# A change to a kernel

A Trainium2 kernel in raw Bass. Each change is traced through the code before it is run; then its result is given, and at the end why.

## The inputs

From the reference program:

~~~python
kernel_name = 'mk_xattn_ffn_d1_seqx_r4_383a61'
~~~

The reference program's inputs, by name, type and shape:

~~~text
x: float32 [1, 2048, 256]
ctx_768: float32 [1, 1601, 192]
mask_BxS2_bk0: bool [1, 1601]
L0_xattn_ln_x_g: float32 [192]
L0_xattn_ln_x_b: float32 [192]
L0_xattn_ln_l_g: float32 [256]
L0_xattn_ln_l_b: float32 [256]
L0_xattn_qn_g: float32 [64]
L0_xattn_kn_g: float32 [64]
L0_xattn_Wq: float32 [256, 256]
L0_xattn_Wkv: float32 [512, 192]
L0_xattn_Wlkv: float32 [512, 256]
L0_xattn_Wo: float32 [256, 256]
L0_xattn_bo: float32 [256]
L0_ffn_router_w: float32 [8, 256]
L0_ffn_w13: float32 [8, 256, 1024]
L0_ffn_w2: float32 [8, 512, 256]
~~~

## The kernel

This version passes the check below. Parts that the changes do not touch are left out, as marked.

~~~python
import concourse.bass as bass
from concourse import mybir
from contextlib import ExitStack
F32 = mybir.dt.float32
F32R = mybir.dt.float32r
I32 = mybir.dt.int32
U32 = mybir.dt.uint32
U8 = mybir.dt.uint8
ALU = mybir.AluOpType
ACT = mybir.ActivationFunctionType
AX = mybir.AxisListType.X
P = 128
TOK, DIM = 2048, 256
CTX, CIN = 1601, 192
H, D = 4, 64
E, I = 8, 512
NT = TOK // P
NC = -(-CTX // P)
NK = NC + NT
KEYS = NK * P
# ... lines 21 to 26 stand in the diff
NM = QB * NG
ROWS = 2 * TOK
BLK = P
NBLK = (ROWS - E) // BLK + E
EW = (DIM // P) * 2 * I + (I // P) * DIM
WC = 512
# ... lines 33 to 36 left out
class Step:
    def __init__(self, i, off):
        self.i, self.off = i, off
# ... lines 40 to 43 left out
    def half(self):
# ... lines 45 to 48 left out
    def back(self, k):
        return Step(self.i, self.off - k)
def run_steps(eng, lo, hi, body):
    if (hi - lo) % 2 or hi - lo < 4 or lo < 5:
        body(Step(None, lo))
        if hi - lo > 1:
            run_steps(eng, lo + 1, hi, body)
        return
    with eng.Fori(0, (hi - lo) // 2) as i:
        body(Step(i, lo))
        body(Step(i, lo + 1))
# ... lines 60 to 65 stand in the diff
        return at.enter_context(nc.sbuf_tensor(name, shape, dt))
    def bank(name, n=1, at=stack):
        return at.enter_context(nc.psum_tensor(name, [P, n, 512], F32))
    with stack:
        names = {}
        def sem(name):
            if name not in names:
                names[name] = stack.enter_context(nc.semaphore(name))
            return names[name]
        ident = sb("ident", [P, P])
# ... lines 76 to 84 left out
        pro = ExitStack()
        ctxt = sb("ctxt", [P, NC, CIN], at=pro)
# ... lines 87 to 92 stand in the diff
        hTe = sb("hTe", [P, 2, I // P, P], F32R)
        ysb = sb("ysb", [P, 2, DIM])
# ... lines 95 to 103 stand in the diff
        wc = sb("wc", [P, 2, 2 * DIM], at=t0)
        xT = sb("xT", [P, 2, 2, P], at=t0)
        m_u8 = sb("m_u8", [P, NC], U8, at=t0)
# ... lines 107 to 113 stand in the diff
        ss = sb("ss", [P, 2 * H], at=t0)
# ... lines 115 to 129 stand in the diff
        t1.close()
        top.close()
        t2 = ExitStack()
# ... lines 133 to 135 left out
        ost = sb("ost", [P, 2, DIM], at=t2)
# ... lines 137 to 181 left out
        W = sb("W", [P, E, 2, EW], F32R)
        ph = ExitStack()
        bX = [bank(f"bX{i}", at=ph) for i in range(2)]
        bA = [bank(f"bA{i}", at=ph) for i in range(2)]
        bV = [bank(f"bV{i}", at=ph) for i in range(2)]
        bK = bank("bK", at=ph)
        bSq = bank("bSq", at=ph)
        ph.close()
        bS = [bank(f"bS{i}", 2, at=ph) for i in range(2)]
        bM = bank("bM", 2, at=ph)
        bPV = bank("bPV", at=ph)
        bT = bank("bT", at=ph)
# ... lines 194 to 203 left out
        bH = bank("bH", at=ph)
# ... lines 205 to 223 stand in the diff
                if ch < n13:
                    k, c = divmod(ch * WC, 2 * I)
                    return w13[e, k * P:(k + 1) * P, c:c + WC]
                k = (ch - n13) * WC // DIM
                return w2[e, k * P:(k + WC // DIM) * P, :].rearrange("(k p) n -> p k n", p=P)
            def load(e, ch):
# ... lines 230 to 232 left out
                sp.dma_start(dst, src(e, ch)).then_inc(sem(f"raw{ch % 2}"), 16)
            load(0, 0)
# ... lines 235 to 243 stand in the diff
                    load(e + (ch + 2) // NCH, (ch + 2) % NCH)
            for ch in range(NCH):
# ... lines 246 to 254 stand in the diff
            xt = x.rearrange("(t p) d -> t p d", p=P)
            ot = out[0:TOK, :].rearrange("(t p) d -> t p d", p=P)
            xlt = xln_d.rearrange("(t p) d -> t p d", p=P)
            def load_x(s):
                sp.dma_start(xin[:, s.par, :], xt[s.v, :, :]).then_inc(sem(f"xin{s.par}"), 16)
# ... lines 260 to 288 left out
        def _(pool):
            def held():
                pool.sem_inc(sem("pool_held"), 1)
            pool.memset(ident[:], 0.0).then_inc(sem("id0"), 1)
            pool.memset(ctxt[:, NC - 1, :], 0.0).then_inc(sem("ctx_pad"), 1)
            pool.memset(mcol[:], 0.0).then_inc(sem("mc0"), 1)
            pool.wait_ge(sem("id0"), 1)
# ... lines 296 to 305 stand in the diff
                        pool.wait_ge(sem("kT_mm"), t.v - 1)
                    pool.wait_ge(sem("mcol"), 1)
                    held()
                    pool.tensor_copy(knat[:, t.par, :, D + 1], mcol[:, bass.ds(t.v, 1)].to_broadcast([P, H]))\
                        .then_inc(sem("kmask"), 1)
# ... lines 311 to 327 stand in the diff
                n = NCH * i + ch
                half = NCH // 2 * i + ch // 2
                pool.wait_ge(sem(f"raw{ch % 2}"), 16 * half + 16)
                return n, half
            def split_body(i, ch, first):
                n, half = split(i, ch)
                if not first:
                    pool.wait_ge(sem(f"wst{ch % 2}"), 32 * half)
# ... lines 336 to 349 stand in the diff
            pool.iota(iot_i[:], pattern=[[1, P]], base=0, channel_multiplier=0).then_inc(sem("iota"), 1)
# ... lines 351 to 394 left out
        def _(act):
# ... lines 396 to 405 left out
            act.dma_start(m_u8[:, 0:NC - 1], mask[0:(NC - 1) * P].rearrange("(t p) -> p t", p=P),
# ... lines 407 to 448 stand in the diff
                act.copy(Q1[D:2 * D, par, :], bT[0:D, 0, :]).then_inc(sem("q1h"), 1)
# ... lines 450 to 471 stand in the diff
                    if not (s.i is None and s.off < 2):
# ... lines 473 to 514 left out
        def _(dve):
            link_n = [0]
            def link(ins):
                link_n[0] += 1
                ins.then_inc(sem("link"), 1)
                dve.wait_ge(sem("link"), link_n[0])
            dve.memset(eps[:], LN_EPS).then_inc(sem("eps"), 1)
            dve.wait_ge(sem("m_in"), 32)
            dve.wait_ge(sem("mc0"), 1)
            NF = NC - 1
            link(dve.tensor_scalar(mcol[:, 0:NF], m_u8[:, 0:NF], -1.0, BIG, ALU.add, ALU.mult))
            link(dve.memset(mcol[:, NF:NC], -BIG))
            dve.tensor_scalar(mcol[0:CTX - NF * P, NF:NC], m_u8[0:CTX - NF * P, NF:NC], -1.0, BIG, ALU.add, ALU.mult)\
                .then_inc(sem("mcol"), 1)
# ... lines 529 to 558 stand in the diff
                        dve.wait_ge(sem("v_mm"), s.v - 1)
                    for k in range(2):
                        r = P if (k == 0 or a == 'l') else CIN - P
                        g0 = 0 if a == 'c' else 4
# ... lines 563 to 608 stand in the diff
            link(dve.tensor_tensor(va[:, L], rsd[:, L], rsd[:, L], ALU.mult))
            dve.tensor_tensor(va[:, L], va[:, L], mvs[:, L, 1], ALU.mult).then_inc(sem("v2"), 1)
# ... lines 611 to 628 stand in the diff
                dve.tensor_tensor(Q1[0:D, par, :], bT[0:D, 0, :], Q2[0:D, par, :].bitcast(F32), ALU.subtract)\
                    .then_inc(sem("q_lo"), 1)
            def piece(v, k):
                i, g = divmod(k, NG)
                w = min(PIECE, KEYS - g * PIECE)
                dve.wait_ge(sem("m_mm"), NM * v + k + 1)
                if w > 512:
                    src = bM[:, :, :].rearrange("p b c -> p (b c)")[:, 0:w]
                else:
                    src = bM[:, 0, 0:w]
                dve.tensor_reduce(mpart[:, i, g:g + 1], src, AX, ALU.max).then_inc(sem("m_red"), 1)
            def maxima(v):
                dve.wait_ge(sem("m_red"), NM * v + NM)
# ... lines 642 to 678 stand in the diff
                    if not (t.i is None and t.off < 2):
                        dve.wait_ge(sem(f"ox{t.par}"), 16 * t.half)
                        dve.wait_ge(sem(f"ol{t.par}"), 16 * t.half)
# ... lines 682 to 816 left out
            for lo, hi, a in FFN_SEGMENTS:
                run_steps(dve, lo, hi, lambda s, a=a: ffn(s, *a))
# ... lines 819 to 825 stand in the diff
                        r = P if (k == 0 or a == 'l') else CIN - P
                        last = pe.transpose(bX[s.par][0:r, 0, k * P:(k + 1) * P],
                                            xn[:, s.par, k * P:k * P + r], ident[:])
                    last.then_inc(sem("xT_mm"), 1)
                if b:
# ... lines 831 to 870 stand in the diff
                pe.wait_ge(sem("qst"), v + 1)
                if not isinstance(v, int) or v:
                    pe.wait_ge(sem("c_row"), v)
# ... lines 874 to 880 stand in the diff
                if not (isinstance(v, int) and v == 0 and k == 0):
                    pe.wait_ge(sem("m_red"), NM * v + k)
# ... lines 883 to 950 stand in the diff
                if a:
                    pe.wait_ge(sem("ost"), s.v + 1)
                    for k in range(2):
                        last = pe.transpose(bFT[s.par][:, 0, k * P:(k + 1) * P], ost[:, s.par, k * P:(k + 1) * P],
                                            ident[:])
                    last.then_inc(sem("oT_mm"), 1)
                if b:
# ... lines 958 to 961 left out
                    for k in range(2):
                        last = pe.matmul(bFY[t.par][:, 0, 0:DIM], oT[:, t.par, k, :], wot[:, k, :],
# ... lines 964 to 1003 left out
            def ffn(s, x_, g, h):
# ... lines 1005 to 1025 left out
                if g:
                    for k in range(2):
                        last = three(bU[t.par][:, 0, :], xTe[:, t.par, 0, k, :], xTe[:, t.par, 1, k, :], W, eg,
                                     k * 2 * I + I, I, k == 0, k == 1)
                    last.then_inc(sem("u_mm"), 1)
                if x_:
# ... lines 1032 to 1034 left out
                    for k in range(2):
                        last = pe.transpose(bXe[:, 0, k * P:(k + 1) * P], xg[:, s.par, k * P:(k + 1) * P], ident[:])
                    last.then_inc(sem("xTe_mm"), 1)
                if h:
# ... lines 1039 to 1041 left out
                    for k in range(I // P):
                        last = three(bY[:, 0, 0:DIM], hTe[:, 0, k, :], hTe[:, 1, k, :], W, eh,
                                     2 * 2 * I + k * DIM, DIM, k == 0, k == I // P - 1)
# ... lines 1045 to 1050 stand in the diff
    import numpy as np
# ... lines 1052 to 1071 left out
~~~

## The check

Each version is built for the chip and then run in the instruction-level simulator with its race detector on. The run must end, and the outputs must be finite and agree with the reference within bounds. A version can fail by a data race, a semaphore race, a deadlock, NaN or inf, wrong values, a read of memory that it has not written, or a refusal by the build. The simulator fills memory that was never written with NaN and refuses most reads of bytes that still belong to an earlier tile. The race detector takes semaphore waits and drains, with what follows from them, as order. Queue order serves between TensorE's matmuls and transposes, except in the row-tile case below; on another engine it does not order a compute instruction's write after an earlier compute instruction's read, whatever the distance. It also counts as data races, when nothing orders them, two engines on one PSUM bank and 32-partition quadrant, reads included; two matmuls from different row tiles of one tiling mode into one bank and quadrant; and two Pool instructions in which different Q7 cores both read or both write the same 16 partitions, the cores being counted from each operand's start partition. A wait on an engine's compute instruction covers its earlier compute instructions. Most reads of SBUF or PSUM bytes last written under another tensor's name are refused, padding included.

## Change 1, to the kernel above

~~~diff
--- before.py
+++ after.py
@@ -21,6 +21,7 @@
 A = D + 2
 QB = 4
 NB = NT // QB
+VW = 2 * D + 1
 NP = (NK + 1) // 2
 PIECE = 1024
 NG = -(-KEYS // PIECE)
@@ -60,6 +61,7 @@
 def build(nc, x, ctx_in, mask, ln_x_g, ln_x_b, ln_l_g, ln_l_b, qn_g, kn_g, w_lat, w_ctx, wo_t, bo,
           router_t, w13, w2, out):
     xln_d = nc.dram_tensor("xln_d", [TOK, DIM], F32, kind="Internal").ap()
+    v_d = nc.dram_tensor("v_d", [H, P, NK, VW], F32, kind="Internal").ap()
     wsp_d = nc.dram_tensor("wsp_d", [E, P, 2, EW], F32, kind="Internal").ap()
     stack = ExitStack()
     def sb(name, shape, dt=F32, at=stack):
@@ -87,6 +89,8 @@
         knat = sb("knat", [P, 2, H, A], at=pro)
         xn = sb("xn", [P, 2, DIM], at=pro)
         pro.close()
+        Ph = sb("Ph", [P, 2, 2, QB * P], F32R, at=pro)
+        pro.close()
         xg = sb("xg", [P, 2, DIM])
         xTe = sb("xTe", [P, 2, 2, 2, P], F32R)
         hs = sb("hs", [P, I])
@@ -95,9 +99,8 @@
         big = ExitStack()
         S1 = sb("S1", [P, H, KEYS], F32R, at=big)
         S2 = sb("S2", [P, H, KEYS], F32R, at=big)
-        qnat = sb("qnat", [P, NT, H, A], at=big)
+        qnat = sb("qnat", [P, QB + H * NT, A], at=big)
         top = ExitStack()
-        V = sb("V", [P, NK, H, D + 1], at=top)
         t0 = ExitStack()
         xall = sb("xall", [P, NT, DIM], at=t0)
         wl = sb("wl", [P, 2, 3 * DIM], at=t0)
@@ -107,7 +110,7 @@
         gq = sb("gq", [P, 2, D], at=t0)
         gs = sb("gs", [P, D], at=t0)
         mvs = sb("mvs", [P, NK, 2], at=t0)
-        st6 = sb("st6", [P, 2, 6], at=t0)
+        st6 = sb("st6", [P, NK, 6], at=t0)
         rsd = sb("rsd", [P, NK], at=t0)
         sda = sb("sda", [P, NK], at=t0)
         va = sb("va", [P, NK], at=t0)
@@ -115,15 +118,20 @@
         nrm = sb("nrm", [P, 2 * H], at=t0)
         rn0 = sb("rn0", [P, 2 * H], at=t0)
         rn = sb("rn", [P, 2 * H], at=t0)
+        Vs = sb("Vs", [P, 2, H, VW], F32R, at=t0)
         t0.close()
         t1 = ExitStack()
+        V = sb("V", [P, 2, NK, VW], F32R, at=t1)
         Q1 = sb("Q1", [P, 2, QB * P], F32R, at=t1)
         Q2 = sb("Q2", [P, 2, QB * P], F32R, at=t1)
-        PT = sb("PT", [P, 2, 2, QB * P], at=t1)
+        part = ExitStack()
+        PT = sb("PT", [P, 2, 2, QB * P], at=part)
+        part.close()
+        Pl = sb("Pl", [P, 2, 2, QB * P], F32R, at=t1)
         qst = sb("qst", [P, QB, A], at=t1)
         wraw = sb("wraw", [P, 2, WC], at=t1)
         whi = sb("whi", [P, 2, WC], F32R, at=t1)
-        wlo = sb("wlo", [P, 2, WC], F32R, at=t1)
+        oT_a = sb("oT_a", [P, QB * P], at=t1)
         mpart = sb("mpart", [P, QB, NG], at=t1)
         cmax = sb("cmax", [P, QB], at=t1)
         orec = sb("orec", [P, QB], at=t1)
@@ -205,19 +213,33 @@
         bY = bank("bY", at=ph)
         ph.close()
         block = stack.enter_context(nc.Block())
+        q_by_head = qnat[:, QB:, :].rearrange("p (h t) a -> p h t a", t=NT)
         def heads(ap, lo=0, n=D):
             return ap.rearrange("p (h d) -> p h d", h=ap.shape[1] // n)
         @block.sync
         def _(sp):
-            sp.dma_start(ctxt[:, 0:NC - 1, :], ctx_in[0:(NC - 1) * P, :].rearrange("(t p) d -> p t d", p=P))\
-                .then_inc(sem("ctx_in"), 16)
+            for n, (lo, hi) in enumerate(CTX_LOADS):
+                sp.dma_start(ctxt[:, lo:hi, :], ctx_in[lo * P:hi * P, :].rearrange("(t p) d -> p t d", p=P))\
+                    .then_inc(sem(f"ctx_in{n}"), 16)
             sp.wait_ge(sem("ctx_pad"), 1)
             sp.dma_start(ctxt[0:CTX - (NC - 1) * P, NC - 1, :], ctx_in[(NC - 1) * P:CTX, :])\
-                .then_inc(sem("ctx_in2"), 16)
+                .then_inc(sem("ctx_in_l"), 16)
             sp.dma_start(xall[:], x.rearrange("(t p) d -> p t d", p=P)).then_inc(sem("x_in"), 16)
             sp.dma_start(wl[:], w_lat.rearrange("(k p) n -> p k n", p=P)).then_inc(sem("wl_in"), 16)
+            def v_store(s):
+                sp.wait_ge(sem("v_lo"), s.v + 1)
+                sp.dma_start(v_d[:, :, s.v, :].rearrange("h p c -> p h c"), Vs[:, s.par, :, :].bitcast(F32))\
+                    .then_inc(sem(f"v_st{s.par}"), 16)
+            run_steps(sp, 0, NK, v_store)
+            def v_load(h):
+                sp.dma_start(V[:, h % 2, :, :].bitcast(F32), v_d[h]).then_inc(sem(f"v_in{h % 2}"), 16)
+            for j in range(2):
+                sp.wait_ge(sem(f"v_st{j}"), (NK + 1 - j) // 2 * 16)
             sp.wait_ge(sem("klo"), NK)
             sp.wait_ge(sem("s1"), NK)
+            sp.wait_ge(sem("q_s"), NT)
+            v_load(0)
+            v_load(1)
             NCH = EW // WC
             def src(e, ch):
                 n13 = (DIM // P) * 2 * I // WC
@@ -235,9 +257,9 @@
             load(0, 1)
             def store(e, i, ch):
                 sp.wait_ge(sem("wsplit"), NCH * i + ch + 1)
-                for part, buf in enumerate((whi, wlo)):
-                    sp.dma_start(wsp_d[e, :, part, ch * WC:(ch + 1) * WC], buf[:, ch % 2, :].bitcast(F32))\
-                        .then_inc(sem(f"wst{ch % 2}"), 16)
+                for part, buf in enumerate((whi[:, ch % 2, :].bitcast(F32), wraw[:, ch % 2, :])):
+                    sp.dma_start(wsp_d[e, :, part, ch * WC:(ch + 1) * WC], buf).then_inc(sem(f"wst{ch % 2}"), 16)
+                sp.wait_ge(sem(f"wst{ch % 2}"), 32 * (NCH // 2 * i + ch // 2) + 32)
             with sp.Fori(0, E - 1) as e:
                 for ch in range(NCH):
                     store(e, e, ch)
@@ -246,9 +268,10 @@
                 store(E - 1, E - 1, ch)
                 if ch + 2 < NCH:
                     load(E - 1, ch + 2)
-            for j in range(2):
-                sp.wait_ge(sem(f"wst{j}"), E * NCH // 2 * 32)
-            sp.wait_ge(sem("o_ev"), 4 * NB)
+            for h in range(2, H):
+                sp.wait_ge(sem("pv"), 2 + NP * NB * (h - 1))
+                v_load(h)
+            sp.wait_ge(sem("o_ev"), UNITS + 1)
             sp.dma_start(bob[:], bo.partition_broadcast(P)).then_inc(sem("c_bo"), 16)
             sp.dma_start(wot[:], wo_t.rearrange("(k p) n -> p k n", p=P)).then_inc(sem("c_wo"), 16)
             sp.dma_start(rt[:], router_t.rearrange("(k p) n -> p k n", p=P)).then_inc(sem("c_rt"), 16)
@@ -296,10 +319,13 @@
             pool.affine_select(out=ident[:], in_=ident[:], compare_op=ALU.not_equal, fill=1.0, base=0,
                                pattern=[[-1, P]], channel_multiplier=1).then_inc(sem("ident"), 1)
             pool.memset(knat[:, :, :, D:D + 1], -1.0).then_inc(sem("kn0"), 1)
-            pool.memset(qnat[:, :, :, D:D + 1], 0.0).then_inc(sem("qn0"), 1)
-            pool.memset(qnat[:, :, :, D + 1:D + 2], 1.0).then_inc(sem("qn0"), 1)
-            pool.memset(V[:, :, :, D:D + 1], 1.0).then_inc(sem("v1"), 1)
-            def pro(s, mk, qs, s1):
+            pool.memset(xT[CIN - P:P, :, 1, :], 0.0).then_inc(sem("xT0"), 1)
+            pool.memset(wc[CIN - P:P, 1, :], 0.0).then_inc(sem("wc0"), 1)
+            pool.memset(Vs[:, :, :, D:D + 1].bitcast(F32), 1.0).then_inc(sem("v1"), 1)
+            pool.memset(S2[D:P, :, :].bitcast(F32), 0.0).then_inc(sem("s20"), 1)
+            pool.memset(qnat[:, :, D:D + 1], 0.0).then_inc(sem("qn0"), 1)
+            pool.memset(qnat[:, :, D + 1:D + 2], 1.0).then_inc(sem("qn0"), 1)
+            def pro(s, mk, qs):
                 if mk:
                     t = s.back(1)
                     if not (t.i is None and t.off < 2):
@@ -311,17 +337,10 @@
                 if qs:
                     t = s.back(1 + NC)
                     pool.wait_ge(sem("q_n"), t.v + 1)
-                    pool.tensor_tensor(qnat[:, t.v, :, 0:D], qnat[:, t.v, :, 0:D],
+                    pool.tensor_tensor(q_by_head[:, :, t.v, 0:D], q_by_head[:, :, t.v, 0:D],
                                        gs[:].unsqueeze(1).to_broadcast([P, H, D]), ALU.mult)\
                         .then_inc(sem("q_s"), 1)
-                if s1:
-                    t = s.back(2)
-                    pool.wait_ge(sem("s2"), t.v + 1)
-                    held()
-                    pool.tensor_copy(S1[0:D, :, bass.ds(t.v * P, P)], S2[0:D, :, bass.ds(t.v * P, P)])\
-                        .then_inc(sem("s1"), 1)
-            for lo, hi, a in ((1, 2, (1, 0, 0)), (2, NC + 1, (1, 0, 1)), (NC + 1, NK + 1, (1, 1, 1)),
-                              (NK + 1, NK + 2, (0, 0, 1))):
+            for lo, hi, a in ((1, NC + 1, (1, 0)), (NC + 1, NK + 1, (1, 1))):
                 run_steps(pool, lo, hi, lambda s, a=a: pro(s, *a))
             NCH = EW // WC
             def split(i, ch):
@@ -336,14 +355,14 @@
                 held()
                 pool.tensor_copy(whi[:, ch % 2, :], wraw[:, ch % 2, :]).then_inc(sem("whi"), 1)
                 pool.wait_ge(sem("whi"), n + 1)
-                pool.tensor_tensor(wlo[:, ch % 2, :], wraw[:, ch % 2, :], whi[:, ch % 2, :].bitcast(F32),
+                pool.tensor_tensor(wraw[:, ch % 2, :].bitcast(F32R), wraw[:, ch % 2, :], whi[:, ch % 2, :].bitcast(F32),
                                    ALU.subtract).then_inc(sem("wsplit"), 1)
             for ch in range(NCH):
                 split_body(0, ch, ch < 2)
             with pool.Fori(1, E) as e:
                 for ch in range(NCH):
                     split_body(e, ch, False)
-            pool.wait_ge(sem("o_ev"), 4 * NB)
+            pool.wait_ge(sem("o_ev"), UNITS + 1)
             pool.wait_ge(sem("wst0"), E * NCH // 2 * 32)
             pool.wait_ge(sem("wst1"), E * NCH // 2 * 32)
             pool.memset(zrow[:], 0.0).then_inc(sem("zrow"), 1)
@@ -407,42 +426,50 @@
                           allow_slow_non_contiguous=True).then_inc(sem("m_in"), 16)
             act.dma_start(m_u8[0:CTX - (NC - 1) * P, NC - 1:NC],
                           mask[(NC - 1) * P:CTX].rearrange("(p a) -> p a", a=1)).then_inc(sem("m_in"), 16)
-            act.wait_ge(sem("st_c"), NC)
+            act.wait_ge(sem("bn"), NC)
             act.activation(sda[:, 0:NC], mvs[:, 0:NC, 1], ACT.Sqrt, bias=eps[:, 0:1]).then_inc(sem("sd_c"), 1)
             def pro(s, b, c):
                 if b:
-                    t = s.back(1)
-                    first = t.i is None and t.off == 0
+                    t = s.back(2)
+                    lo = 0 if b == 'l' else DIM
                     act.wait_ge(sem("qk_mm"), t.v + 1)
-                    if not first:
+                    if not (t.i is None and t.off < 1):
                         act.wait_ge(sem("ss"), t.v)
-                    lo = 0 if b == 'l' else DIM
                     act.activation(bSq[:, 0, lo:2 * DIM], bA[t.par][:, 0, lo:2 * DIM], ACT.Square)\
                         .then_inc(sem("sq"), 1)
+                kT = bK[0:A, 0, :].rearrange("p (h c) -> p h c", h=H)
+                if c:
+                    c_ = s.back(3)
+                    act.wait_ge(sem("kT_mm"), c_.v + 1)
+                    act.copy(S2[0:A, :, bass.ds(c_.v * P, P)], kT).then_inc(sem("s2"), 1)
+                if b:
                     act.wait_ge(sem("v_mm"), t.v + 1)
-                    act.copy(V[:, t.v, :, 0:D], heads(bV[t.par][:, 0, 0:DIM])).then_inc(sem("vcopy"), 1)
+                    if not (t.i is None and t.off < 2):
+                        act.wait_ge(sem(f"v_st{t.par}"), 16 * t.half)
+                    act.copy(Vs[:, t.par, :, 0:D], heads(bV[t.par][:, 0, 0:DIM])).then_inc(sem("v_hi"), 1)
+                    lo = 0 if b == 'l' else H
                     act.wait_ge(sem("ss"), t.v + 1)
-                    lo = 0 if b == 'l' else H
                     act.activation(nrm[:, lo:2 * H], ss[:, lo:2 * H], ACT.Sqrt, scale=1.0 / D)\
                         .then_inc(sem("nrm"), 1)
                 if c:
-                    t = s.back(2)
-                    act.wait_ge(sem("kT_mm"), t.v + 1)
-                    act.copy(S2[0:A, :, bass.ds(t.v * P, P)],
-                             bK[0:A, 0, :].rearrange("p (h c) -> p h c", h=H)).then_inc(sem("s2"), 1)
+                    act.copy(S1[0:D, :, bass.ds(c_.v * P, P)], kT[0:D]).then_inc(sem("s1"), 1)
             def lat_sd():
-                act.wait_ge(sem("st_l"), NT)
+                act.wait_ge(sem("bn"), NK)
                 act.activation(sda[:, NC:NK], mvs[:, NC:NK, 1], ACT.Sqrt, bias=eps[:, 0:1]).then_inc(sem("sd_l"), 1)
                 act.wait_ge(sem("v2"), 1)
                 act.activation(sda[:, NC:NK], va[:, NC:NK], ACT.Sqrt, bias=eps[:, 0:1]).then_inc(sem("sd_l"), 1)
-            for lo, hi, a in ((1, 2, ('c', 0)), (2, NC - 1, ('c', 1))):
-                run_steps(act, lo, hi, lambda s, a=a: pro(s, *a))
+            act.wait_ge(sem("v1"), 1)
+            act.wait_ge(sem("s20"), 1)
+            run_steps(act, 2, 3, lambda s: pro(s, 'c', 0))
+            run_steps(act, 3, LAT_AT + 2, lambda s: pro(s, 'c', 1))
             lat_sd()
-            for lo, hi, a in ((NC - 1, NC + 1, ('c', 1)), (NC + 1, NK + 1, ('l', 1)), (NK + 1, NK + 2, (0, 1))):
+            for lo, hi, a in ((LAT_AT + 2, NC + 2, ('c', 1)), (NC + 2, NK + 2, ('l', 1)), (NK + 2, NK + 3, (0, 1))):
                 run_steps(act, lo, hi, lambda s, a=a: pro(s, *a))
             act.sem_inc(sem("exp"), 2)
             act.wait_ge(sem("klo"), NK)
+            act.wait_ge(sem("q_s"), NT)
             act.wait_ge(sem("q1w"), 1)
+            act.wait_ge(sem("q20"), 1)
             def q_evac(v, par):
                 act.wait_ge(sem("qT_mm"), v + 1)
                 act.copy(Q2[0:A, par, :], bT[0:A, 0, :]).then_inc(sem("q2"), 1)
@@ -450,22 +477,28 @@
             def c_row(v, par):
                 act.wait_ge(sem("cT_mm"), v + 1)
                 act.copy(Q2[D:D + 1, par, :], bT[0:1, 0, :]).then_inc(sem("c_row"), 1)
+            def unit(u, j):
+                for p in range(NP):
+                    g = NP * u + p
+                    w = 2 if 2 * p + 1 < NK else 1
+                    sl = (NP * j + p) % 2
+                    act.wait_ge(sem("s_mm"), g + 1)
+                    act.wait_ge(sem("pv"), g + 1)
+                    act.activation(PT[:, sl, 0:w, :], bS[sl][:, 0:w, :], ACT.Exp).then_inc(sem("exp"), 1)
+                    act.wait_ge(sem("exp"), g + 3)
+                    act.copy(Ph[:, sl, 0:w, :], PT[:, sl, 0:w, :]).then_inc(sem("p_hi"), 1)
+                    if p == 0:
+                        q_evac(u + 1, (j + 1) % 2)
+                c_row(u + 1, (j + 1) % 2)
+                act.wait_ge(sem("pv"), NP * (u + 1) + 2)
+                act.wait_ge(sem("oT_a"), u + 1)
+                act.copy(oT_a[0:D + 1, :], bPV[0:D + 1, 0, :]).then_inc(sem("o_cp"), 1)
             q_evac(0, 0)
             c_row(0, 0)
-            with act.Fori(0, NB) as n:
-                for h in range(H):
-                    u = H * n + h
-                    for p in range(NP):
-                        g = NP * u + p
-                        w = 2 if 2 * p + 1 < NK else 1
-                        act.wait_ge(sem("s_mm"), g + 1)
-                        act.wait_ge(sem("pv"), g + 1)
-                        sl = (NP * h + p) % 2
-                        act.activation(PT[:, sl, 0:w, :], bS[sl][:, 0:w, :], ACT.Exp).then_inc(sem("exp"), 1)
-                        if p == 1:
-                            q_evac(u + 1, (h + 1) % 2)
-                        if p == NP - 2:
-                            c_row(u + 1, (h + 1) % 2)
+            for h in range(H):
+                with act.Fori(0, NB // 2) as i:
+                    for j in range(2):
+                        unit(NB * h + 2 * i + j, j)
             def fin(s, a, b, c):
                 if a:
                     act.wait_ge(sem("oT_mm"), s.v + 1)
@@ -529,30 +562,29 @@
             dve.wait_ge(sem("gq"), 32)
             dve.scalar_tensor_tensor(gs[:], gq[:, 0, :], SCALE, gq[:, 1, :], ALU.mult, ALU.mult)\
                 .then_inc(sem("gs"), 1)
-            dve.wait_ge(sem("ctx_in"), 16)
-            def stats(src, t, n, done):
-                if n:
-                    dve.wait_ge(sem("bn"), n)
-                dve.bn_stats(st6[:, n % 2, :], src).then_inc(sem("bn0"), 1)
-                dve.wait_ge(sem("bn0"), n + 1)
-                dve.bn_aggr(mvs[:, t, :], st6[:, n % 2, :]).then_inc(sem("bn"), 1)
-                done and dve.wait_ge(sem("bn"), n + 1)
-                dve.sem_inc(sem(done), 1) if done else None
-            for t in range(NC):
-                if t == NC - 1:
-                    dve.wait_ge(sem("ctx_in2"), 16)
-                stats(ctxt[:, t, :], t, t, "st_c")
+            def stats(src, t):
+                dve.bn_stats(st6[:, t, :], src).then_inc(sem("bn0"), 1)
+            def aggregate(lo, hi):
+                for t in range(lo, hi):
+                    dve.wait_ge(sem("bn0"), t + 1)
+                    dve.bn_aggr(mvs[:, t, :], st6[:, t, :]).then_inc(sem("bn"), 1)
+            for n, (lo, hi) in enumerate(CTX_LOADS):
+                dve.wait_ge(sem(f"ctx_in{n}"), 16)
+                for t in range(lo, hi):
+                    stats(ctxt[:, t, :], t)
+            dve.wait_ge(sem("ctx_in_l"), 16)
+            stats(ctxt[:, NC - 1, :], NC - 1)
+            aggregate(0, NC)
             dve.wait_ge(sem("sd_c"), 1)
             link(dve.reciprocal(rsd[:, 0:NC], sda[:, 0:NC]))
-            def apply(s, kind):
-                t = s
+            def apply(t, kind):
                 src = ctxt[:, t.v, :] if kind == 'c' else xall[:, t.back(NC).v, :]
                 w = CIN if kind == 'c' else DIM
                 if not (t.i is None and t.off < 2):
                     dve.wait_ge(sem("xT_mm"), t.v - 1)
                 dve.tensor_scalar(xn[:, t.par, 0:w], src, mvs[:, t.v, 0:1], rsd[:, bass.ds(t.v, 1)],
                                   ALU.subtract, ALU.mult).then_inc(sem("ln"), 1)
-            def pro(s, a, b, c, ln):
+            def pro(s, a, ln, b, c):
                 if a:
                     dve.wait_ge(sem("xT_mm"), s.v + 1)
                     if not (s.i is None and s.off < 2):
@@ -563,46 +595,52 @@
                         dve.tensor_scalar(xT[0:r, s.par, k, :], bX[s.par][0:r, 0, k * P:(k + 1) * P],
                                           cols[0:r, g0 + k:g0 + k + 1], cols[0:r, g0 + 2 + k:g0 + 3 + k],
                                           ALU.mult, ALU.add).then_inc(sem("xT"), 1)
+                if ln:
+                    apply(s.back(-1), ln)
                 if b:
-                    t = s.back(1)
+                    t = s.back(2)
                     lo = 0 if b == 'l' else H
                     dve.wait_ge(sem("sq"), t.v + 1)
                     dve.tensor_reduce(ss[:, lo:2 * H], heads(bSq[:, 0, lo * D:2 * DIM]), AX, ALU.add)\
                         .then_inc(sem("ss"), 1)
                 if c:
-                    t = s.back(2)
-                    dve.wait_ge(sem("s2"), t.v + 1)
-                    dve.tensor_tensor(S1[D:2 * D, :, bass.ds(t.v * P, P)],
+                    c_ = s.back(3)
+                    dve.wait_ge(sem("s2"), c_.v + 1)
+                    dve.tensor_tensor(S1[D:2 * D, :, bass.ds(c_.v * P, P)],
                                       bK[0:D, 0, :].rearrange("p (h c) -> p h c", h=H),
-                                      S2[0:D, :, bass.ds(t.v * P, P)].bitcast(F32), ALU.subtract)\
+                                      S2[0:D, :, bass.ds(c_.v * P, P)].bitcast(F32), ALU.subtract)\
                         .then_inc(sem("klo"), 1)
                 if b:
-                    t = s.back(1)
+                    dve.wait_ge(sem("v_hi"), t.v + 1)
+                    dve.tensor_tensor(Vs[:, t.par, :, D + 1:VW], heads(bV[t.par][:, 0, 0:DIM]),
+                                      Vs[:, t.par, :, 0:D].bitcast(F32), ALU.subtract).then_inc(sem("v_lo"), 1)
                     dve.wait_ge(sem("nrm"), t.v + 1)
                     dve.tensor_scalar(rn0[:, lo:2 * H], nrm[:, lo:2 * H], RMS_EPS, None, ALU.max)\
                         .then_inc(sem("rn0"), 1)
                     dve.wait_ge(sem("rn0"), t.v + 1)
                     dve.reciprocal(rn[:, lo:2 * H], rn0[:, lo:2 * H]).then_inc(sem("rn"), 1)
                     dve.wait_ge(sem("rn"), t.v + 1)
-                    if b == 'l':
-                        dve.tensor_tensor(qnat[:, t.back(NC).v, :, 0:D], heads(bA[t.par][:, 0, 0:DIM]),
-                                          rn[:, 0:H].unsqueeze(2).to_broadcast([P, H, D]), ALU.mult)\
-                            .then_inc(sem("q_n"), 1)
                     if not (t.i is None and t.off < 2):
                         dve.wait_ge(sem("kT_mm"), t.v - 1)
                     dve.tensor_tensor(knat[:, t.par, :, 0:D], heads(bA[t.par][:, 0, DIM:2 * DIM]),
                                       rn[:, H:2 * H].unsqueeze(2).to_broadcast([P, H, D]), ALU.mult)\
                         .then_inc(sem("knat"), 1)
-                if ln:
-                    apply(s.back(-1), ln)
+                    if b == 'l':
+                        dve.tensor_tensor(q_by_head[:, :, t.back(NC).v, 0:D], heads(bA[t.par][:, 0, 0:DIM]),
+                                          rn[:, 0:H].unsqueeze(2).to_broadcast([P, H, D]), ALU.mult)\
+                            .then_inc(sem("q_n"), 1)
             dve.wait_ge(sem("cols"), 128)
             apply(Step(None, 0), 'c')
-            run_steps(dve, 0, 1, lambda s: pro(s, 'c', 0, 0, 'c'))
-            run_steps(dve, 1, 2, lambda s: pro(s, 'c', 'c', 0, 'c'))
-            run_steps(dve, 2, NC - 1, lambda s: pro(s, 'c', 'c', 1, 'c'))
+            dve.wait_ge(sem("xT0"), 1)
+            dve.wait_ge(sem("v1"), 1)
+            run_steps(dve, 0, 2, lambda s: pro(s, 'c', 'c', 0, 0))
+            run_steps(dve, 2, 3, lambda s: pro(s, 'c', 'c', 'c', 0))
+            run_steps(dve, 3, LAT_AT + 1, lambda s: pro(s, 'c', 'c', 'c', 1))
             dve.wait_ge(sem("x_in"), 16)
             for t in range(NT):
-                stats(xall[:, t, :], NC + t, NC + t, "st_l")
+                stats(xall[:, t, :], NC + t)
+            aggregate(NC, NK)
+            run_steps(dve, LAT_AT + 1, LAT_AT + 2, lambda s: pro(s, 'c', 'c', 'c', 1))
             L = slice(NC, NK)
             dve.wait_ge(sem("sd_l"), 1)
             link(dve.reciprocal(rsd[:, L], sda[:, L]))
@@ -611,18 +649,23 @@
             dve.wait_ge(sem("sd_l"), 2)
             link(dve.reciprocal(va[:, L], sda[:, L]))
             link(dve.tensor_tensor(rsd[:, L], rsd[:, L], va[:, L], ALU.mult))
-            for lo, hi, a in ((NC - 1, NC, ('c', 'c', 1, 'l')), (NC, NC + 1, ('l', 'c', 1, 'l')),
-                              (NC + 1, NK - 1, ('l', 'l', 1, 'l')), (NK - 1, NK, ('l', 'l', 1, 0)),
-                              (NK, NK + 1, (0, 'l', 1, 0)), (NK + 1, NK + 2, (0, 0, 1, 0))):
+            for lo, hi, a in ((LAT_AT + 2, NC - 1, ('c', 'c', 'c', 1)), (NC - 1, NC, ('c', 'l', 'c', 1)),
+                              (NC, NC + 2, ('l', 'l', 'c', 1)), (NC + 2, NK - 1, ('l', 'l', 'l', 1)),
+                              (NK - 1, NK, ('l', 0, 'l', 1)), (NK, NK + 2, (0, 0, 'l', 1)),
+                              (NK + 2, NK + 3, (0, 0, 0, 1))):
                 run_steps(dve, lo, hi, lambda s, a=a: pro(s, *a))
             dve.wait_ge(sem("q_s"), NT)
             dve.wait_ge(sem("s1"), NK)
             dve.wait_ge(sem("nrm"), NK)
+            for j in range(2):
+                dve.wait_ge(sem(f"v_st{j}"), (NK + 1 - j) // 2 * 16)
             dve.memset(cmax[:], 0.0).then_inc(sem("q1w"), 1)
-            def q_stage(v, blk, h):
+            dve.memset(Q2[D:P, :, :].bitcast(F32), 0.0).then_inc(sem("q20"), 1)
+            dve.memset(oT_a[:], 1.0).then_inc(sem("o_cp"), 1)
+            def q_stage(v, src):
                 if not isinstance(v, int) or v:
                     dve.wait_ge(sem("qT_mm"), v)
-                dve.tensor_copy(qst[:], qnat[:, bass.ds(blk * QB, QB), h, :]).then_inc(sem("qst"), 1)
+                dve.tensor_copy(qst[:], qnat[:, bass.ds(QB + src * QB, QB), :]).then_inc(sem("qst"), 1)
             def q_lo(v, par):
                 dve.wait_ge(sem("q2"), v + 1)
                 dve.wait_ge(sem("q1h"), v + 1)
@@ -642,37 +685,52 @@
                 if not isinstance(v, int) or v:
                     dve.wait_ge(sem("cT_mm"), v)
                 dve.tensor_reduce(cmax[:], mpart[:], AX, ALU.max).then_inc(sem("cmax"), 1)
+            def o_out(v):
+                dve.wait_ge(sem("oT_a"), v + 1)
+                o = bT[:, 0, 0:QB * (D + 1)].rearrange("p (i d) -> p i d", i=QB)
+                dve.reciprocal(orec[:], o[:, :, D]).then_inc(sem("orec"), 1)
+                dve.wait_ge(sem("orec"), v + 1)
+                dve.tensor_tensor(qnat[:, bass.ds(v * QB, QB), 0:D], o[:, :, 0:D],
+                                  orec[:].unsqueeze(2).to_broadcast([P, QB, D]), ALU.mult).then_inc(sem("o_ev"), 1)
+            def unit(u, j, last):
+                q_stage(u + 1, (u + 1) % UNITS if last else u + 1)
+                for p in range(NP):
+                    g = NP * u + p
+                    w = 2 if 2 * p + 1 < NK else 1
+                    sl = (NP * j + p) % 2
+                    if (p, 0) in SLOTS:
+                        piece(u + 1, SLOTS.index((p, 0)))
+                    dve.wait_ge(sem("p_hi"), g + 1)
+                    dve.tensor_tensor(Pl[:, sl, 0:w, :], PT[:, sl, 0:w, :],
+                                      Ph[:, sl, 0:w, :].bitcast(F32), ALU.subtract).then_inc(sem("p_lo"), 1)
+                    if p == 0:
+                        q_lo(u + 1, (j + 1) % 2)
+                    if p == 2:
+                        o_out(u)
+                    if (p, 1) in SLOTS:
+                        piece(u + 1, SLOTS.index((p, 1)))
+                    if p == SLOTS[-1][0]:
+                        maxima(u + 1)
             dve.wait_ge(sem("q1w"), 1)
-            q_stage(0, 0, 0)
+            q_stage(0, 0)
             q_lo(0, 0)
             for k in range(NM):
                 piece(0, k)
             maxima(0)
-            with dve.Fori(0, NB) as n:
-                for h in range(H):
-                    u = H * n + h
-                    nxt, hn = (n, h + 1) if h + 1 < H else ((n + 1) % NB, 0)
-                    q_stage(u + 1, nxt, hn)
-                    q_lo(u + 1, hn % 2)
-                    for k in range(NM):
-                        piece(u + 1, k)
-                    maxima(u + 1)
-                    dve.wait_ge(sem("pv"), NP * (u + 1) + 2)
-                    pv = bPV[:, 0, 0:QB * (D + 1)].rearrange("p (i d) -> p i d", i=QB)
-                    dve.reciprocal(orec[:], pv[:, :, D]).then_inc(sem("orec"), 1)
-                    dve.wait_ge(sem("orec"), u + 1)
-                    dve.tensor_tensor(qnat[:, bass.ds(n * QB, QB), h, 0:D], pv[:, :, 0:D],
-                                      orec[:].unsqueeze(2).to_broadcast([P, QB, D]), ALU.mult)\
-                        .then_inc(sem("o_ev"), 1)
+            for h in range(H):
+                with dve.Fori(0, NB // 2) as i:
+                    for j in range(2):
+                        unit(NB * h + 2 * i + j, j, h == H - 1 and j == 1)
+            o_out(UNITS)
             dve.wait_ge(sem("wst0"), E * (EW // WC) // 2 * 32)
             dve.wait_ge(sem("wst1"), E * (EW // WC) // 2 * 32)
-            dve.wait_ge(sem("o_ev"), H * NB)
+            dve.wait_ge(sem("o_ev"), UNITS + 1)
             dve.wait_ge(sem("c_bo"), 16)
             def fin(s, a, b, d):
                 if a:
                     if not (s.i is None and s.off < 2):
                         dve.wait_ge(sem("oT_mm"), s.v - 1)
-                    dve.tensor_copy(heads(ost[:, s.par, :]), qnat[:, s.v, :, 0:D]).then_inc(sem("ost"), 1)
+                    dve.tensor_copy(heads(ost[:, s.par, :]), q_by_head[:, :, s.v, 0:D]).then_inc(sem("ost"), 1)
                 if b:
                     t = s.back(1)
                     dve.wait_ge(sem(f"xin{t.par}"), 16 * t.half + 16)
@@ -819,7 +877,17 @@
         @block.tensor
         def _(pe):
             pe.wait_ge(sem("ident"), 1)
-            def pro(s, a, b, c):
+            def pro(s, c, a, b):
+                if c:
+                    t = s.back(3)
+                    pe.wait_ge(sem("knat"), t.v + 1)
+                    pe.wait_ge(sem("kmask"), t.v + 1)
+                    if not (t.i is None and t.off < 1):
+                        pe.wait_ge(sem("s1"), t.v)
+                        pe.wait_ge(sem("klo"), t.v)
+                    for h in range(H):
+                        last = pe.transpose(bK[0:A, 0, h * P:(h + 1) * P], knat[:, t.par, h, :], ident[:])
+                    last.then_inc(sem("kT_mm"), 1)
                 if a:
                     pe.wait_ge(sem("ln"), s.v + 1)
                     for k in range(2):
@@ -831,40 +899,32 @@
                     t = s.back(1)
                     pe.wait_ge(sem("xT"), 2 * t.v + 2)
                     if not (t.i is None and t.off < 2):
-                        pe.wait_ge(sem("vcopy"), t.v - 1)
+                        pe.wait_ge(sem("v_lo"), t.v - 1)
                         pe.wait_ge(sem("knat"), t.v - 1)
+                        if b == 'l':
+                            q = t.back(NC + 2)
+                            if not (q.i is None and q.off < 0):
+                                pe.wait_ge(sem("q_n"), q.v + 1)
                     w, lo = (wl, 0) if b == 'l' else (wc, DIM)
-                    rows = (P, P) if b == 'l' else (P, CIN - P)
                     n = 2 * DIM - lo
                     for k in range(2):
-                        r = rows[k]
-                        last = pe.matmul(bA[t.par][:, 0, lo:2 * DIM], xT[0:r, t.par, k, :], w[0:r, k, 0:n],
+                        last = pe.matmul(bA[t.par][:, 0, lo:2 * DIM], xT[:, t.par, k, :], w[:, k, 0:n],
                                          start=k == 0, stop=k == 1)
                     last.then_inc(sem("qk_mm"), 1)
                     for k in range(2):
-                        r = rows[k]
-                        last = pe.matmul(bV[t.par][:, 0, 0:DIM], xT[0:r, t.par, k, :], w[0:r, k, n:n + DIM],
+                        last = pe.matmul(bV[t.par][:, 0, 0:DIM], xT[:, t.par, k, :], w[:, k, n:n + DIM],
                                          start=k == 0, stop=k == 1)
                     last.then_inc(sem("v_mm"), 1)
-                if c:
-                    t = s.back(2)
-                    pe.wait_ge(sem("knat"), t.v + 1)
-                    pe.wait_ge(sem("kmask"), t.v + 1)
-                    if not (t.i is None and t.off < 1):
-                        pe.wait_ge(sem("s2"), t.v)
-                        pe.wait_ge(sem("klo"), t.v)
-                    for h in range(H):
-                        last = pe.transpose(bK[0:A, 0, h * P:(h + 1) * P], knat[:, t.par, h, :], ident[:])
-                    last.then_inc(sem("kT_mm"), 1)
             pe.wait_ge(sem("kn0"), 1)
-            run_steps(pe, 0, 1, lambda s: pro(s, 'c', 0, 0))
+            run_steps(pe, 0, 1, lambda s: pro(s, 0, 'c', 0))
             pe.wait_ge(sem("wc_in"), 16)
             pe.wait_ge(sem("wc_in2"), 16)
-            run_steps(pe, 1, 2, lambda s: pro(s, 'c', 'c', 0))
-            run_steps(pe, 2, NC, lambda s: pro(s, 'c', 'c', 1))
+            pe.wait_ge(sem("wc0"), 1)
+            run_steps(pe, 1, 3, lambda s: pro(s, 0, 'c', 'c'))
+            run_steps(pe, 3, NC, lambda s: pro(s, 1, 'c', 'c'))
             pe.wait_ge(sem("wl_in"), 16)
-            for lo, hi, a in ((NC, NC + 1, ('l', 'c', 1)), (NC + 1, NK, ('l', 'l', 1)),
-                              (NK, NK + 1, (0, 'l', 1)), (NK + 1, NK + 2, (0, 0, 1))):
+            for lo, hi, a in ((NC, NC + 1, (1, 'l', 'c')), (NC + 1, NK, (1, 'l', 'l')),
+                              (NK, NK + 1, (1, 0, 'l')), (NK + 1, NK + 3, (1, 0, 0))):
                 run_steps(pe, lo, hi, lambda s, a=a: pro(s, *a))
             pe.sem_inc(sem("pv"), 2)
             def q_T(v):
@@ -874,7 +934,7 @@
                 for i in range(QB):
                     last = pe.transpose(bT[0:A, 0, i * P:(i + 1) * P], qst[:, i, :], ident[:])
                 last.then_inc(sem("qT_mm"), 1)
-            def piece(v, h, k):
+            def piece(v, h, par, k):
                 i, g = divmod(k, NG)
                 if k == 0:
                     pe.wait_ge(sem("q2"), v + 1)
@@ -883,68 +943,90 @@
                 lo, hi = g * PIECE, min((g + 1) * PIECE, KEYS)
                 for b, c in enumerate(range(lo, hi, 512)):
                     w = min(512, hi - c)
-                    last = pe.matmul(bM[:, b, 0:w], Q2[0:A, h % 2, i * P:(i + 1) * P], S2[0:A, h, c:c + w],
+                    last = pe.matmul(bM[:, b, 0:w], Q2[:, par, i * P:(i + 1) * P], S2[:, h, c:c + w],
                                      start=True, stop=True)
                 last.then_inc(sem("m_mm"), 1)
             def c_T(v):
                 pe.wait_ge(sem("cmax"), v + 1)
-                pe.wait_ge(sem("q1h"), v + 1)
-                pe.wait_ge(sem("q_lo"), v + 1)
+                if isinstance(v, int) and v == 0:
+                    pe.wait_ge(sem("q1h"), 1)
+                    pe.wait_ge(sem("q_lo"), 1)
+                else:
+                    pe.wait_ge(sem("o_ev"), v)
                 for i in range(QB):
                     last = pe.transpose(bT[0:1, 0, i * P:(i + 1) * P], cmax[:, i:i + 1], ident[:])
                 last.then_inc(sem("cT_mm"), 1)
+            def o_T(v):
+                pe.wait_ge(sem("o_cp"), v + 1)
+                if not isinstance(v, int):
+                    pe.wait_ge(sem("q1h"), v + 2)
+                    pe.wait_ge(sem("q_lo"), v + 2)
+                else:
+                    pe.wait_ge(sem("c_row"), v + 1)
+                for i in range(QB):
+                    last = pe.transpose(bT[:, 0, i * (D + 1):(i + 1) * (D + 1)], oT_a[0:D + 1, i * P:(i + 1) * P],
+                                        ident[0:D + 1, 0:D + 1])
+                last.then_inc(sem("oT_a"), 1)
             pe.wait_ge(sem("klo"), NK)
             pe.wait_ge(sem("s1"), NK)
-            pe.wait_ge(sem("vcopy"), NK)
-            pe.wait_ge(sem("v1"), 1)
+            pe.wait_ge(sem("v_lo"), NK)
+            pe.wait_ge(sem("q20"), 1)
             q_T(0)
             for k in range(NM):
-                piece(0, 0, k)
+                piece(0, 0, 0, k)
             c_T(0)
-            slots = [(p, 0) for p in range(2, NP - 2)] + [(p, 1) for p in range(2, 2 + NM - (NP - 4))]
-            slots.sort()
-            with pe.Fori(0, NB) as n:
-                for h in range(H):
-                    u = H * n + h
-                    hn = (h + 1) % H
-                    def scores(p):
-                        g = NP * u + p
-                        sl = (NP * h + p) % 2
-                        if p == 0:
-                            pe.wait_ge(sem("c_row"), u + 1)
-                        pe.wait_ge(sem("exp"), g + 1)
-                        for j, c in enumerate(range(2 * p, min(2 * p + 2, NK))):
-                            pe.matmul(bS[sl][:, j, :], S1[:, h, c * P:(c + 1) * P], Q1[:, h % 2, :],
-                                      start=True, stop=False)
-                            last = pe.matmul(bS[sl][:, j, :], S2[0:A, h, c * P:(c + 1) * P], Q2[0:A, h % 2, :],
-                                             start=False, stop=True)
-                        last.then_inc(sem("s_mm"), 1)
-                    def outputs(p):
-                        g = NP * u + p
-                        sl = (NP * h + p) % 2
-                        if p == 0:
-                            pe.wait_ge(sem("o_ev"), u)
-                        pe.wait_ge(sem("exp"), g + 3)
-                        for j, c in enumerate(range(2 * p, min(2 * p + 2, NK))):
-                            for i in range(QB):
-                                last = pe.matmul(bPV[:, 0, i * (D + 1):(i + 1) * (D + 1)],
-                                                 PT[:, sl, j, i * P:(i + 1) * P], V[:, c, h, :],
-                                                 start=c == 0 and i == 0, stop=c == NK - 1,
-                                                 skip_group_check=True)
-                        last.then_inc(sem("pv"), 1)
-                    for p in range(NP):
-                        scores(p)
-                        if p == 1:
-                            q_T(u + 1)
-                        if (p, 0) in slots:
-                            piece(u + 1, hn, slots.index((p, 0)))
-                        if p == NP - 1:
-                            c_T(u + 1)
-                        if p:
-                            outputs(p - 1)
-                        if (p, 1) in slots:
-                            piece(u + 1, hn, slots.index((p, 1)))
-                    outputs(NP - 1)
+            def unit(h, u, j, hn):
+                def scores(p):
+                    g = NP * u + p
+                    sl = (NP * j + p) % 2
+                    if p == 0:
+                        pe.wait_ge(sem("c_row"), u + 1)
+                    pe.wait_ge(sem("exp"), g + 1)
+                    for b, c in enumerate(range(2 * p, min(2 * p + 2, NK))):
+                        pe.matmul(bS[sl][:, b, :], S1[:, h, c * P:(c + 1) * P], Q1[:, j, :], start=True, stop=False)
+                        last = pe.matmul(bS[sl][:, b, :], S2[:, h, c * P:(c + 1) * P], Q2[:, j, :],
+                                         start=False, stop=True)
+                    last.then_inc(sem("s_mm"), 1)
+                def outputs(p):
+                    g = NP * u + p
+                    sl = (NP * j + p) % 2
+                    if p == 0:
+                        pe.wait_ge(sem("o_cp"), u + 1)
+                    tiles = list(enumerate(range(2 * p, min(2 * p + 2, NK))))
+                    pe.wait_ge(sem("p_hi"), g + 1)
+                    for b, c in tiles:
+                        pe.matmul(bPV[0:D + 1, 0, :], V[:, h % 2, c, 0:D + 1], Ph[:, sl, b, :],
+                                  start=c == 0, stop=False, skip_group_check=True)
+                        pe.matmul(bPV[0:D, 0, :], V[:, h % 2, c, D + 1:VW], Ph[:, sl, b, :],
+                                  start=False, stop=False, skip_group_check=True)
+                    pe.wait_ge(sem("p_lo"), g + 1)
+                    for b, c in tiles:
+                        last = pe.matmul(bPV[0:D + 1, 0, :], V[:, h % 2, c, 0:D + 1],
+                                         Pl[:, sl, b, :],
+                                         start=False, stop=c == NK - 1, skip_group_check=True)
+                    last.then_inc(sem("pv"), 1)
+                for p in range(NP):
+                    scores(p)
+                    if p == 0:
+                        q_T(u + 1)
+                    if (p, 0) in SLOTS:
+                        piece(u + 1, hn, (j + 1) % 2, SLOTS.index((p, 0)))
+                    if p == 2:
+                        o_T(u)
+                    if p >= 2:
+                        outputs(p - 2)
+                    if (p, 1) in SLOTS:
+                        piece(u + 1, hn, (j + 1) % 2, SLOTS.index((p, 1)))
+                c_T(u + 1)
+                outputs(NP - 2)
+                outputs(NP - 1)
+            for h in range(H):
+                pe.wait_ge(sem(f"v_in{h % 2}"), 16 * (h // 2) + 16)
+                with pe.Fori(0, NB // 2) as i:
+                    for j in range(2):
+                        hn = h if j == 0 else (h + (i + 1) // (NB // 2)) % H
+                        unit(h, NB * h + 2 * i + j, j, hn)
+            o_T(UNITS)
             pe.wait_ge(sem("c_wo"), 16)
             pe.wait_ge(sem("c_rt"), 16)
             def fin(s, a, b, c, d):
@@ -1045,6 +1127,11 @@
                     last.then_inc(sem("y_e"), 1)
             for lo, hi, a in FFN_SEGMENTS:
                 run_steps(pe, lo, hi, lambda s, a=a: ffn(s, *a))
+UNITS = H * NB
+CTX_LOADS = ((0, 2), (2, NC - 1))
+LAT_AT = 6
+SLOTS = sorted([(p, 0) for p in range(1, NP - 1)] + [(p, 1) for p in (4, 7, 10)])
+assert len(SLOTS) == NM
 FFN_SEGMENTS = ((0, 1, (1, 0, 0)), (1, 2, (1, 1, 0)), (2, NBLK, (1, 1, 1)), (NBLK, NBLK + 1, (0, 1, 1)),
                 (NBLK + 1, NBLK + 2, (0, 0, 1)))
 def kernel(**inputs):
~~~

### Trace

1. Hunks in order.
- `VW`=129; DRAM `v_d`; `Ph` reuses `pro`'s bytes.
- `qnat` becomes [P,68,66]; `top` loses `V`; `st6` widens; `Vs` joins t0.
- t1: `V`, `PT`, `Pl` (after `part.close()`), `oT_a`; `wlo` gone; view `q_by_head`.
- SP: split ctx loads, `v_store`, `v_load`, `wraw` stored, `o_ev` 17.
- Pool: new memsets, S1 copy removed, in-place split.
- ACT: deeper prologue, `Vs` hi, S1 copy, `unit` with `Ph`, `oT_a`.
- DVE: stats, `v_lo`, `Pl`, `o_out`, memsets of `Q2`, `oT_a`.
- PE: reordered prologue, full-K matmuls, `o_T`, three-term PV.
- `UNITS`=16, `SLOTS`, `LAT_AT`=6.

2. Constants. NC=13, NK=29, KEYS=3712, NP=15, NG=4, NM=16. SLOTS has 13+3=16 entries, ending at (13,0); the assert holds.

3. SBUF, bytes per partition. S1+S2 118784; qnat 17952; pro region max(ctxt 9984+knat 2112+xn 2048=14144, Ph 8192). t1: V 29928, Q1+Q2 8192, PT/Pl 8192, qst 1056, wraw+whi 8192, oT_a 2048, small 96: 57704. Printed persistent: xg 2048, xTe 4096, hs 2048, hTe 4096, ysb 2048, ident 512: 14848. These come to 209288, since xg to ysb reuse the pro region's freed bytes. The old kernel: 118784 + qnat 16896 + V 30160 + t1 (8192+8192+1056+12288+96=29824) + 14848 = 210512. The new sum is smaller than a sum that built.

4. `Pl` against `PT`. `part.close()` frees PT, and `Pl` has the same size and is allocated next, so the two alias. Without that alias the sum would be 217480, above the about 208 KiB that are usable of the partition in the Trainium skill, SBUF — State Buffer, so the alias is needed. DVE reads PT slot and writes Pl in place. The next PT access is ACT's Exp write, never a read under the PT name. Is the Exp write ordered after PE's read of Pl? Exp g waits `pv >= g+1`. With the preset of 2, that means outputs(g-2), which use the same slot, have completed. Those waited `p_lo >= g-1`, which waited `p_hi`. This also orders the `Ph` rewrite. The odd NP keeps the parity: sl=(15j+p)%2 equals g%2 because u and j share parity.

5. Deadlock in a unit? PE scores(p) needs exp g-2 done; ACT exp g-2 needs outputs(g-4), issued earlier. At p=2: `o_T(u)` needs `o_cp >= u+1`, `q1h`, `q_lo >= u+2`; ACT gives q1h at p==0, DVE q_lo at p==0. DVE `o_out(u)` follows `p_hi` g=2, which needs pv of g=0: outputs(0) follows o_T on PE, with no dependence on o_out. PE `piece` k waits m_red of k-1; DVE piece (1,0) precedes p_lo(1), and PE issues it before outputs. At (4,1): PE issues piece(4,0), outputs(2), piece(4,1); DVE issues piece(4,0), p_lo(4), piece(4,1). p_lo(4) needs exp 4, hence outputs(2): issued. PE piece(5,0) needs the m_red of (4,1): met. End: DVE piece(13,0), p_lo(13) needs outputs(11), issued at p=13; maxima; PE `c_T` then outputs(13), (14). ACT exp 14 needs outputs(12), issued at p=14. No cycle.

6. bT sharing. q_T(u+1) waits `c_row >= u+1`; ACT's copies then DVE q_lo after `q1h`; o_T waits both; o_out after `oT_a`; c_T waits `o_ev >= u+1`; c_row after `cT_mm`. The final `o_T(16)` waits `c_row >= 17`, given by c_row(16). Is ACT's `c_row` copy ordered after the last o_T? c_T follows o_T on PE. Each access is chained.

7. `oT_a` and bPV. `o_cp` starts at 1 from the DVE memset; ACT's copy for unit u raises it to u+2. o_T(v) waits v+1, unit v-1's data; v=0 transposes ones. ACT copies after `pv >= 15(u+1)+2` and `oT_a >= u+1`. outputs(0) of u waits `o_cp >= u+1`. Counts: o_ev reaches 17, matching `UNITS + 1`. bPV: `start=c == 0` on 65 rows covers quadrants 0 to 2; the 64-row matmuls accumulate inside them.

8. `qnat` shift. o_out(v) writes rows 4v..4v+3, where unit v-1's Q stood (4+4(v-1)). Its reader, q_stage(v-1), is an earlier DVE read; o_out waits `oT_a`, which follows q_T(v) on PE, which waited `qst`. Last unit: `(u+1) % UNITS` gives 0, rows 4..7, rewritten by o_out(1); ordered through `qT_mm >= 16`, after c_T waits on `o_ev`. With h=3, j=1, i=0: u=13, src 14, right. Column D stays 0, D+1 stays 1.

9. Prologue bK. ACT copies S2 (`s2`), DVE subtracts from bK after `s2 >= c_.v+1`, and ACT copies `kT[0:D]` from bK into S1 at the end of `pro`. Both read bK quadrants 0 and 1. In steps with b, ACT waits `ss >= t.v+1` before the S1 copy, but DVE issues the `ss` reduce before the `klo` subtract. So `ss` does not cover klo. Does anything else order them? ACT then increments `nrm`; DVE waits `nrm` only after klo. ACT's S1 copy has no wait on `klo`; DVE's klo has no wait on `s1`. DVE order in step s: ss, wait s2, klo. ACT order: Square, S2 copy, v_mm wait, Vs copy, ss wait, nrm, S1 copy. The `v_st` wait covers v_lo of t-2, from two steps earlier, whose klo was c_-2. At s=3: ACT waits ss>=2, and DVE's klo for tile 0 comes after that increment. Neither access is ordered with the other. The Trainium skill, PSUM — Partial Sum Buffer, states that a ScalarE read with a VectorE read on one bank and quadrant collides, and the check counts it. In the last step (0,1) there is no wait at all between the S2 and S1 copies. The old S1 copy read S2 from SBUF on Pool and had no such pair.

10. Can the wait `ss >= t.v` or the engine order rescue it? The next DVE increment ACT waits on is `ss` of step s+1, after the S1 copy. The printed ACT and DVE `pro` bodies are complete in the diff and the listing together, so no hidden wait sits there. The race stands from tile 0.

11. Other prologue points. bA: PE rewrite waits `knat` and now `q_n`; ACT Square precedes through sq, ss. bV: DVE v_lo after `v_hi`; PE waits `v_lo`. `Vs` rewrite waits `v_st >= 16*t.half`; DVE follows through `v_hi`. Pool zeroes `xT[64:128,:,1,:]` and DVE waits `xT0`. The `wc` memset touches partitions 64..127; the wc DMAs are left out. Pool's S2 memset covers partitions 64, 65 before ACT's wait on `s20`. The two qnat memsets write the same partitions with the same cores.

12. Build legality. The memsets and DMAs write F32R tensors through F32 bitcasts, with matching dtypes on both DMA sides; the Trainium skill does not say whether the build rejects such a producer for an fp32r matmul. The 65-column moving and stationary shapes show no printed violation.

13. Later phase. `v_load(0)` overwrites t0 bytes after `v_st`, `klo`, `s1`, `q_s`; s1=29 follows ACT's last nrm. `v_load(2)` waits `pv >= 62`, head 0 done; `v_load(3)` 122. `load` into `wraw` follows the new `wst` wait.

14. Weighing. A build refusal is possible but not shown. The unordered ACT and DVE reads of bK occur on every schedule, at prologue step 3, ahead of all attention code. The forecast is a data race of the PSUM bank kind.

Verdict before the run: it fails with a data race (chance of passing: 10 in 100).

### Result

The version failed with a data race.

~~~text
RaceCondition: Serialization hazard (Pool instruction with Q7 core 4 writing SBUF partitions 64-79 then Pool instruction with Q7 core 0 writing SBUF partitions 64-79): the earlier instruction is Pool instruction #10 and engine Pool is only synchronized with Pool instructions through #5 when the current instruction issues; two Q7 cores both reading, or both writing, the same 16 SBUF partitions at the same time can corrupt data and hang the Pool engine (seen on trn2 hardware). Make the Pool engine wait for the earlier instruction's completion before it issues the current one.
Earlier instruction:
I-410 :  PL Memset out=[dt.float32@knat_set+64:[[528, 128], [66, 8]]] mode=Const constant=3212836864  update:S[kn0]++1
Current instruction:
I-411 :  PL Memset out=[dt.float32@xT_set+32896:[[512, 64], [256, 2], [1, 128]]] mode=Const constant=0  update:S[xT0]++1
~~~

## Trying a fix

In the message, instruction #10, I-410, is the `knat` memset: it starts at partition 0, so core 4 writes partitions 64-79. Current I-411 is the new `xT` memset: it starts at `CIN - P` = 64, so core 0 writes them. Pool has waited only through #5. The added `xT`, `wc` and `S2` memsets start at 64, while `Vs` and `qnat` start at 0, so the same slip returns at `Vs`, `S2` and `qnat`. Pool must wait at each change of start partition; grouping the three that start at 64 leaves two changes, covered by waits on `kn0` and `s20`. Separately, step 9's hazard stands: after `s2`, DVE's `klo` subtraction and ACT's S1 copy both read `bK` quadrants 0 and 1 unordered. ACT needs a `klo` wait there.

~~~diff
--- before.py
+++ after.py
@@ -320,8 +320,10 @@
                                pattern=[[-1, P]], channel_multiplier=1).then_inc(sem("ident"), 1)
             pool.memset(knat[:, :, :, D:D + 1], -1.0).then_inc(sem("kn0"), 1)
+            pool.wait_ge(sem("kn0"), 1)
             pool.memset(xT[CIN - P:P, :, 1, :], 0.0).then_inc(sem("xT0"), 1)
             pool.memset(wc[CIN - P:P, 1, :], 0.0).then_inc(sem("wc0"), 1)
+            pool.memset(S2[D:P, :, :].bitcast(F32), 0.0).then_inc(sem("s20"), 1)
+            pool.wait_ge(sem("s20"), 1)
             pool.memset(Vs[:, :, :, D:D + 1].bitcast(F32), 1.0).then_inc(sem("v1"), 1)
-            pool.memset(S2[D:P, :, :].bitcast(F32), 0.0).then_inc(sem("s20"), 1)
             pool.memset(qnat[:, :, D:D + 1], 0.0).then_inc(sem("qn0"), 1)
             pool.memset(qnat[:, :, D + 1:D + 2], 1.0).then_inc(sem("qn0"), 1)
@@ -453,4 +455,5 @@
                         .then_inc(sem("nrm"), 1)
                 if c:
+                    act.wait_ge(sem("klo"), c_.v + 1)
                     act.copy(S1[0:D, :, bass.ds(c_.v * P, P)], kT[0:D]).then_inc(sem("s1"), 1)
             def lat_sd():
~~~

Each Pool wait covers every earlier Pool instruction, so no two cores share partitions 64-127 unordered, and the waited memsets depend on no later event. The `klo` wait cannot close a cycle: DVE's subtraction needs only `ss`, whose Square came earlier on ACT, and `s2`, which ACT gave before. No space or count changes. What remains is a fault in the unrun attention part or left-out lines; a pass is somewhat likelier than not. Chance of passing: 66 in 100.

The patched version passed the check.

The run confirms the two patched places together; the patched version was not run on a chip. The Pool waits cure the fault and keep all the memsets. The `klo` wait gives up the overlap of the two `bK` reads; no run tested it alone. The forecast's "needs only `ss`" is false: DVE's step also waits on `xT_mm`. That closes no cycle, since PE's `s1` and `klo` waits there name earlier tiles.

## Why change 1 failed

The check counts Q7 cores from each operand's start partition, and the rule goes by partition group, so it holds between different tensors. It comes from the check and the message, which reports harm seen on trn2. The Trainium skill, GPSIMD Engine Reference, agrees that consecutive Pool instructions are no barrier between cores. Before the change, the printed memsets after `knat` started at partition 0, so each group kept its core.

The trace in hindsight. The trace reached the outcome by a different cause. Step 9 decided it on the ACT and DVE reads of `bK`, a pair that holds against the code but is not the reported one; whether the check would report it was not run, since the patched version orders it too. Step 11 named the `xT` and `S2` memsets that start at partition 64 and the `wc` memset beside them, yet the Q7 core rule was applied there only to the two `qnat` memsets. Step 3 summed printed buffers only, and step 11 rested on left-out `wc` DMAs. The result settles step 12: the build accepted the kernel.

To carry over. When a change adds or moves a Pool instruction, or changes where an operand starts, map Q7 cores from each operand's start partition against every Pool instruction before or after it with no wait between, even on different tensors. Where different cores both read or both write the same 16 partitions, Pool must wait for the earlier instruction to complete; a wait on that instruction serves, and where the earlier one is a compute instruction, so does a wait on a later Pool compute instruction before the current one, or an explicit drain.
